# A change to a kernel

A Trainium2 kernel in raw Bass. Each change is traced through the code before it is run; then its result is given, and at the end why.

## The inputs

From the reference program:

~~~python
kernel_name = 'mk_hybrid_d1_jaxref_r4_18c4ee'
~~~

The reference program's inputs, by name, type and shape:

~~~text
L0_attn_a_x: float32 [16, 512, 256]
L0_attn_a_Wq: float32 [256, 256]
L0_attn_a_Wk: float32 [256, 256]
L0_attn_a_Wv: float32 [256, 256]
L0_attn_a_Wo: float32 [256, 256]
L0_attn_b_Wq: float32 [256, 256]
L0_attn_b_bq: float32 [256]
L0_attn_b_Wk: float32 [256, 256]
L0_attn_b_bk: float32 [256]
L0_attn_b_Wv: float32 [256, 256]
L0_attn_b_bv: float32 [256]
L0_attn_b_Wf: float32 [16, 256]
L0_attn_b_bf: float32 [16]
L0_attn_b_Wo: float32 [256, 256]
L0_attn_b_bo: float32 [256]
L0_ffn_router_w: float32 [64, 256]
L0_ffn_w_gate: float32 [64, 256, 192]
L0_ffn_w_up: float32 [64, 256, 192]
L0_ffn_w_down: float32 [64, 192, 256]
L0_ffn_ws_gate_up: float32 [256, 384]
L0_ffn_ws_down: float32 [192, 256]
~~~

## The kernel

This version passes the check below. Parts that the changes do not touch are left out, as marked.

~~~python
import math
import numpy as np
def wait(eng, sem, value):
    if not isinstance(value, int) or value > 0:
        eng.wait_ge(sem, value)
def passed_by(eng, passed):
    eng.sem_inc(passed, 1)
def walk(eng, total, trip, look_back, stages):
    deepest = max(lag for lag, _ in stages)
    lead = trip * -(-(deepest + look_back) // trip)
    def step(s, k, peeled):
        for lag, stage in stages:
# ... lines 13 to 35 left out
def attention_project(nc, dram, x_in, wq, wk, wv, const, ahead):
# ... lines 37 to 41 left out
    P, D, H, DK = 128, 256, 16, 16
    TPB, TRIP = 4, 8
    FILL_ROW = 32
    S = TPB * P
    SEQS = 16
    TILES = SEQS * TPB
    HALF = DK // 2
    with ExitStack() as ctx:
        def sb(name, shape, dt=fp32):
            return ctx.enter_context(nc.sbuf_tensor("a1_" + name, shape, dt))
        def pb(name, shape, dt=fp32):
            return ctx.enter_context(nc.psum_tensor("a1_" + name, shape, dt))
        def sem(name):
            return nc.alloc_semaphore("a1_" + name)
# ... lines 56 to 69 left out
        shift = sb("shift", [P, TPB, 1])
# ... lines 71 to 83 left out
        w_turned, w_copied, setup = sem("w_turned"), sem("w_copied"), sem("setup")
# ... lines 85 to 128 left out
        def _(pool):
# ... lines 130 to 135 left out
            def inverse_deviation(n, k):
                j, u = k % TPB, k % 2
                pool.wait_ge(mv_done, n + 1)
                nc.gpsimd.tensor_tensor(var_eps[:, u], mean_var[:, j, 1:2], eps[:], ALU.add).then_inc(ve_done, 1)
# ... lines 140 to 146 left out
            def rotated(n, k):
# ... lines 148 to 150 left out
                nc.gpsimd.tensor_tensor(qk[:, u, :], rot_cos[:, u, :], rot_sin[:, u, :], ALU.add).then_inc(qk_done, 1)
            walk(pool, TILES, TRIP, TRIP, [(0, inverse_deviation), (4, rotated), (6, scale_high)])
        @block.vector
        def _(dve):
# ... lines 155 to 163 left out
            def centre(n, k):
# ... lines 165 to 167 left out
                nc.vector.tensor_scalar(shift[:, j], mean_var[:, j, 0:1], rstd[:, j], -1.0, ALU.mult, ALU.mult).then_inc(shift_done, 1)
            def rotate(n, k):
# ... lines 170 to 178 left out
                for part in range(2):
                    dims = slice(part * HALF, (part + 1) * HALF)
                    sin_b = sin[:, j, dims].rearrange("p (o d) -> p o d", o=1).to_broadcast([P, 2 * H, HALF])
# ... lines 182 to 191 left out
        def _(act):
            for i in range(6):
                act.wait_ge(w_turned, i + 1)
                dst = w_qk[:, :, i * P:(i + 1) * P] if i < 4 else w_v[:, :, (i - 4) * P:(i - 3) * P]
                nc.scalar.activation(dst, ps_t[i % 2][:, 0:2, :], ACT.Copy).then_inc(w_copied, 1)
            def normalise(n, k):
# ... lines 198 to 200 left out
                nc.scalar.activation(xn[:, j, :], xt[:, k, :], ACT.Identity, bias=shift[:, j], scale=rstd[:, j]).then_inc(xn_done, 1)
            def evacuate_x(n, k):
# ... lines 203 to 205 left out
                nc.scalar.activation(xnT[:, u], ps_x[:], ACT.Copy).then_inc(xnT_done, 1)
                if isinstance(n, int) and n < len(ahead) / 2:
                    for held, source in ahead[2 * n:2 * n + 2]:
                        act.dma_start(held, source).then_inc(ahead_loaded, 16)
            def evacuate_v(n, k):
# ... lines 211 to 214 left out
                nc.scalar.activation(v[:, k // TPB, j, :], ps_v[u][:], ACT.Copy).then_inc(v_copied, 1)
            def high(n, k):
# ... lines 217 to 220 left out
                nc.scalar.activation(parts[:, k // TPB, 0, :, j * P:(j + 1) * P], ps_t[u][:], ACT.Copy).then_inc(high_done, 1)
            def middle(n, k):
                j, u = k % TPB, k % 2
                act.wait_ge(rest_done, n + 1)
                nc.scalar.activation(parts[:, k // TPB, 1, :, j * P:(j + 1) * P], rest[:, u, :].rearrange("p (g t) -> p g t", g=4), ACT.Copy,
                                     scale=REST_SCALE).then_inc(mid_done, 1)
            walk(act, TILES, TRIP, TRIP, [(1, normalise), (7, middle), (2, evacuate_x), (3, evacuate_v), (5, high)])
            act.wait_ge(ahead_loaded, 16 * len(ahead))
        @block.tensor
        def _(pe):
            pe.wait_ge(ident_in, 16)
            for i in range(6):
                if i % 2 == 0:
                    pe.wait_ge(w_in[i // 2], 16)
                wait(pe, w_copied, i - 1)
# ... lines 236 to 238 left out
            pe.wait_ge(w_copied, 6)
# ... lines 240 to 265 left out
def attention_mix(nc, dram, x_in, x_out, const):
# ... lines 267 to 271 left out
    P, D, H, DK, S = 128, 256, 16, 16, 512
    SEQS, QT = 16, S // P
    PAIRS = H // 2
    PERIOD = 2 * PAIRS
    TOTAL = SEQS * PAIRS
    HALF = H // 2
# ... lines 278 to 280 left out
    L_TURN, L_S, L_MIX, L_OCOPY, L_OTURN = 1, 5, 7, 8, 10
    L_ATT, L_OUT, L_STORE = (10, 12), (11, 13), 14
    def turns_in_order(order, total):
        at, n = {}, 0
        for s in range(total):
            for name, lag, every, phase in order:
                if 0 <= s - lag < TOTAL and (s - lag) % every == phase:
                    at[name, s] = n
# ... lines 289 to 299 stand in the diff
        def pb(name, shape, dt=fp32):
            return ctx.enter_context(nc.psum_tensor("a2_" + name, shape, dt))
        def sem(name):
            return nc.alloc_semaphore("a2_" + name)
        woT = sb("woT", [P, 2, D])
# ... lines 305 to 310 left out
        xr = [sb(f"xr{u}", [P, QT, D]) for u in range(2)]
# ... lines 312 to 314 left out
        m_parts = sb("m_parts", [2 * HALF, 2, S], fp16)
# ... lines 316 to 318 left out
        att = sb("att", [P, 2, QT, D])
        attT = sb("attT", [P, 2, 4, P])
        xo = sb("xo", [P, 2, 2, D])
        ps_m = [pb(f"ps_m{u}", [P, S]) for u in range(M_RING)]
        ps_s = [pb(f"ps_s{u}", [P, S]) for u in range(S_RING)]
        ps_o = pb("ps_o", [P, S])
        w_turned, w_copied, fill_set = sem("w_turned"), sem("w_copied"), sem("fill_set")
        rows_set = sem("rows_set")
        va_zeroed, va_ones = sem("va_zeroed"), sem("va_ones")
        first_loaded = [[sem(f"first_loaded{u}{f}") for f in range(2)] for u in range(2)]
        v_loaded, va_done, pool_passed = sem("v_loaded"), sem("va_done"), sem("pool_passed")
        xr_loaded = [sem(f"xr_loaded{u}") for u in range(2)]
# ... lines 331 to 337 stand in the diff
            def __init__(self, base, k):
                self.base, self.k = base, k
                self.p, self.u = k % PAIRS, k // PAIRS % 2
            def count(self, per_pair, extra):
                return self.base * PERIOD * per_pair + self.k * per_pair + extra
            def ahead(self, pairs):
                return Pair(self.base, self.k + pairs)
        def turn_of(table, per_period, name, step):
            if isinstance(step.base, int):
                return table.get((name, PERIOD * step.base + step.k), -1)
            first = table[name, PERIOD + step.k]
            assert table[name, TOTAL - 2 * PERIOD + step.k] - first == (TOTAL // PERIOD - 3) * per_period
            return step.base * per_period + (first - per_period)
        def m_turn(name, step):
            return turn_of(M_AT, M_PERIOD, name, step)
        def s_turn(name, step):
            return turn_of(S_AT, S_PERIOD, name, step)
# ... lines 355 to 363 stand in the diff
                for lag, stage in stages:
                    if peeled and not 0 <= PERIOD * base + k - lag < TOTAL:
                        continue
                    stage(Pair(base, k - lag), Pair(base, k))
            for base in range(unrolled):
                for k in range(PERIOD):
                    step(base, k, True)
            with eng.Fori(unrolled, TOTAL // PERIOD) as base:
                for k in range(PERIOD):
                    step(base, k, False)
            for k in range(deepest):
                step(TOTAL // PERIOD, k, True)
        @block.sync
        def _(sp):
            def load_qk(b, u, f):
                for to, source in operands(dram["parts"], qs[u], ks[u], b, f):
                    sp.dma_start(to, source).then_inc(first_loaded[u][f], 16)
# ... lines 381 to 387 stand in the diff
            def sequence(seq, b, u, last):
                before = seq.ahead(-PAIRS)
                first = isinstance(b, int) and b == 0
                if first:
                    load_m(seq, u, 0)
                if not last:
                    scores_read(before, 0)
# ... lines 395 to 397 left out
                if not first:
                    load_m(seq, u, 0)
                wait(sp, va_done, b)
                sp.dma_start(vs[:], x_rows(dram["v"], b)).then_inc(v_loaded, 16)
                if not last:
# ... lines 403 to 409 stand in the diff
            for u in range(2):
                sp.wait_ge(const["parts_stored"][u], 16 * SEQS // 2)
            for b in range(4):
                sequence(Pair(b // 2, b % 2 * PAIRS), b, b % 2, False)
# ... lines 414 to 418 left out
            for q in range(2):
                sp.wait_ge(stored[q], 16)
            sp.dma_start(const["ahead_x"][:].rearrange("p (t d) -> p t d", d=D), x_rows(x_out, 0)).then_inc(const["ahead_loaded"], 16)
        @block.gpsimd
        def _(pool):
# ... lines 424 to 433 left out
            def split(n, step):
# ... lines 435 to 437 left out
                pool.wait_ge(m_drained, m_turn("max7", n) + 1)
                passed_by(pool, pool_passed)
                nc.gpsimd.tensor_copy(high[:], row_max[:, group % 2]).then_inc(high_set, 1)
                pool.wait_ge(high_set, quarter(n))
                passed_by(pool, pool_passed)
                nc.gpsimd.tensor_copy(high_low[:, :, :, 0, :], high[:]).then_inc(high_wide, 1)
                pool.wait_ge(high_wide, quarter(n))
                nc.gpsimd.tensor_tensor(high_low[:, :, :, 1, :], row_max[:, group % 2], high_low[:, :, :, 0, :], ALU.subtract).then_inc(low_set, 1)
            def load_odd(n, step):
# ... lines 447 to 453 stand in the diff
                    pool.dma_start(qs[n.u][row:row + 1, f * 4:(f + 1) * 4, :], m_parts[at:at + 4, f, :]).then_inc(m_odd_loaded[f], 16)
            def spread(n, step):
                if n.p != 0:
                    return
                pool.wait_ge(v_loaded, eighth(n, 16))
                wait(pool, pv_done, n.count(2, -2 * PAIRS))
                passed_by(pool, pool_passed)
                for t in range(QT):
                    last = nc.gpsimd.tensor_copy(heads_of(n.u)[:, t, :, 0:DK], vs[:, t, :].rearrange("p (h d) -> p h d", d=DK))
                last.then_inc(va_done, 1)
            def quarter(n):
# ... lines 465 to 479 stand in the diff
                for i in range(2):
                    last = nc.tensor.transpose(ps_s[0][:, (2 * c + i) * P:(2 * c + i + 1) * P], wo_rows[:, i, c * P:(c + 1) * P], ident[:])
            last.then_inc(w_turned, 1)
            def max_products(t):
                def stage(n, step):
                    u = n.u
                    if n.p % 4 == 0 and t == 0:
                        wait(pe, first_loaded[u][n.p // 4], 16 * 4 * SLOTS * (n.base + u))
                    names = [f"max{2 * t + e}" for e in range(2)]
                    wait(pe, m_drained, m_turn(names[1], step) + 1 - M_RING)
                    for e in range(2):
                        rows = slice(EDGE * e, EDGE * e + PART_ROWS)
                        nc.tensor.matmul(m_bank(names[e], step)[:], qs[u][rows, n.p, t * P:(t + 1) * P], ks[u][rows, n.p, :],
                                         start=True, stop=True).then_inc(m_filled, 1)
                return stage
# ... lines 495 to 516 stand in the diff
                                         start=True, stop=True).then_inc(s_filled, 1)
                return stage
            def mix_values(second):
                def stage(n, step):
                    t = 2 * (n.k % 2) + second
                    group = n.k // 2
                    if t == 0:
                        pe.wait_ge(s_drained, s_turn("score7", n.ahead(1 + L_S)) + 1)
                        wait(pe, o_copied, n.base * (PERIOD // 2) + group)
                        if n.p == 0:
                            pe.wait_ge(va_done, n.base * 2 + n.k // PAIRS + 1)
                    h0 = 4 * (n.p // 2)
                    for j in range(4):
                        last = nc.tensor.matmul(ps_o[VW * j:VW * (j + 1), :], va[n.u][:, t, (h0 + j) * VW:(h0 + j + 1) * VW],
                                                probs[:, group % 2, j, t, :], start=t == 0, stop=t == QT - 1)
                    last.then_inc(pv_done, 1)
                return stage
            def turn_output(n, step):
# ... lines 535 to 537 left out
                pe.wait_ge(o_copied, n.base * (PERIOD // 2) + group + 1)
                wait(pe, m_drained, m_turn("output", step) + 1 - M_RING)
                bank = m_bank("output", step)
                for t in range(QT):
                    last = nc.tensor.transpose(bank[:, t * P:(t + 1) * P], o_sb[:, group % 2, t * P:(t + 1) * P], ident[:])
                last.then_inc(m_filled, 1)
            def turn_att(q):
                def stage(n, step):
# ... lines 546 to 552 stand in the diff
                            at = (2 * t + c) * P
                            last = nc.tensor.transpose(bank[:, at:at + P], att[:, n.u, 2 * q + t, c * P:(c + 1) * P], ident[:])
                    last.then_inc(s_filled, 1)
                return stage
            def project(q):
                def stage(n, step):
# ... lines 559 to 570 stand in the diff
                            (0, max_products(2)), (L_S, scores(2)), (L_MIX, mix_values(0)), (0, max_products(3)), (L_S, scores(3)),
                            (L_ATT[0], turn_att(0)), (L_ATT[1], turn_att(1)), (L_OUT[0], project(0)), (L_OUT[1], project(1))])
        @block.vector
        def _(dve):
            def maxima(t):
                def stage(n, step):
                    for e in range(2):
                        name = f"max{2 * t + e}"
# ... lines 579 to 592 stand in the diff
                group = n.k // 2
                dve.wait_ge(m_filled, m_turn("output", step) + 1)
                heads = m_bank("output", step)[:].rearrange("p (t j w) -> p t j w", t=QT, w=VW)
                nc.vector.reciprocal(rden[:, group % 2], heads[:, :, :, DK]).then_inc(rden_done, 1)
                dve.wait_ge(rden_done, n.base * (PERIOD // 2) + group + 1)
                h0 = 4 * (n.p // 2)
# ... lines 599 to 617 stand in the diff
            nc.scalar.activation(woT[:], ps_s[0][:].rearrange("p (c a) -> p c a", c=2), ACT.Copy).then_inc(w_copied, 1)
            act.wait_ge(fill_set, 1)
            for k in range(2):
                act.wait_ge(const["parts_stored"][k], 16 * SEQS // 2)
            for e in range(2):
                at = slice(EDGE * e + FILL_ROW, EDGE * (e + 1))
                source = fill[at, :].rearrange("p (g t) -> p g t", g=1).to_broadcast([EDGE - FILL_ROW, PAIRS, S])
                nc.scalar.activation(ks[1][at, :, :], source, ACT.Copy).then_inc(rows_set, 1)
            def exponentials(i):
                def stage(n, step):
                    group, j, t = n.k // 2, 2 * (n.k % 2) + i % 2, i // 2
                    if j == 0:
                        wait(act, pv_done, n.count(2, t + 1 - 2 * QT))
                    name = f"score{i}"
# ... lines 632 to 637 stand in the diff
                group = n.k // 2
                act.wait_ge(pv_done, n.count(2, 2))
                wait(act, m_filled, m_turn("output", n.ahead(L_OTURN - 4)) + 1)
                nc.scalar.activation(o_sb[:, group % 2, :], ps_o[:], ACT.Copy).then_inc(o_copied, 1)
            def copy_att(q):
                def stage(n, step):
                    if n.p != PAIRS - 1:
                        return
# ... lines 646 to 653 stand in the diff
    fp32, bf16 = mybir.dt.float32, mybir.dt.bfloat16
    ALU, ACT, AX = mybir.AluOpType, mybir.ActivationFunctionType, mybir.AxisListType
    P, D, T, E, SF, CAP = 128, 256, 8192, 64, 192, 128
    SR = SF - P
    TILES, TPR = T // P, 4
    ROUNDS, S = TILES // TPR, TPR * P
# ... lines 660 to 666 left out
    L_NORM, L_LOGITS, L_GATE = 1, 2, 3
# ... lines 668 to 672 left out
    STEPS = shared_at(ROUNDS - 1) + 3
    with ExitStack() as ctx:
        def sb(name, shape, dt=fp32):
            return ctx.enter_context(nc.sbuf_tensor(f"{tag}f_" + name, shape, dt))
        def pb(name, shape, dt=fp32):
            return ctx.enter_context(nc.psum_tensor(f"{tag}f_" + name, shape, dt))
        def sem(name):
            return nc.alloc_semaphore(f"{tag}f_" + name)
# ... lines 681 to 692 left out
        def in_early(names, shape):
            nonlocal at
            n = math.prod(shape)
            view = early[:, at:at + n].rearrange(f"p ({names}) -> p {names}", **dict(zip(names.split(), shape)))
# ... lines 697 to 699 left out
        ahead = tag == "m1"
# ... lines 701 to 726 left out
        xr = sb("xr", [P, 2, TPR, D])
        xo = sb("xo", [P, 2, TPR, D])
# ... lines 729 to 733 left out
        setup, w_turned, w_copied, pad_stored = (sem(n) for n in ("setup", "w_turned", "w_copied", "pad_stored"))
        x_loaded = [sem(f"x_loaded{k}") for k in range(XB)]
        xr_loaded = [sem(f"xr_loaded{k}") for k in range(2)]
        row_stored = [sem(f"row_stored{k}") for k in range(RB)]
        stored = const[tag + "_shared_stored"]
# ... lines 739 to 746 left out
        gated, tanh_done, swish_done, h_done, down_done, down_copied, added = (sem(n) for n in (
            "gated", "tanh_done", "swish_done", "h_done", "down_done", "down_copied", "added"))
        block = ctx.enter_context(nc.Block(no_gpsimd_drain=True))
        def x_of(s):
            return const["ahead_x"][:].rearrange("p (t d) -> p t d", d=D) if ahead and s == 0 else x[:, s % XB]
# ... lines 752 to 762 left out
        def _(sp):
# ... lines 764 to 769 left out
            def load_residual(r):
                wait(sp, stored[r % 2], 16 * (r // 2))
                sp.dma_start(xr[:, r % 2], rounds_of(x_in, r)).then_inc(xr_loaded[r % 2], 16)
# ... lines 773 to 775 left out
            def store(r):
                sp.wait_ge(added, 2 * (r + 1))
                sp.dma_start(rounds_of(x_out, r), xo[:, r % 2]).then_inc(stored[r % 2], 16)
# ... lines 779 to 806 left out
        def _(pool):
# ... lines 808 to 816 left out
            def inverse_deviation(s):
                pool.wait_ge(mv_done, TPR * (s + 1))
                nc.gpsimd.tensor_tensor(var_eps[:, s % 2], mean_var[:, s % 2, :, 1:2], eps[:].rearrange("p (t o) -> p t o", o=1).to_broadcast([P, TPR, 1]),
                                        ALU.add).then_inc(ve_done, 1)
# ... lines 821 to 834 left out
            def add(r):
                pool.wait_ge(xr_loaded[r % 2], 16 * (r // 2 + 1))
                for q in range(2):
                    half = xo[:, r % 2, 2 * q:2 * q + 2, :]
                    pool.wait_ge(down_copied, 2 * r + q + 1)
                    nc.gpsimd.tensor_tensor(half, half, xr[:, r % 2, 2 * q:2 * q + 2, :], ALU.add).then_inc(added, 1)
            in_turn([(lambda i: i, inverse_deviation, ROUNDS), (lambda i: i + L_GATE, gates, ROUNDS), (lambda r: shared_at(r) + 1, add, ROUNDS)])
        @block.vector
        def _(dve):
            dve.wait_ge(w_turned, 1)
            nc.vector.tensor_copy(rwT[:], ps_x[:, :, 0:E]).then_inc(w_copied, 1)
            dve.wait_ge(w_turned, 2)
            nc.vector.tensor_copy(along[:], ps_l[:, 0:P]).then_inc(w_copied, 1)
            dve.wait_ge(w_copied, 2)
            nc.vector.tensor_scalar(up_to[:], along[:], spare_row[:], None, ALU.is_ge).then_inc(w_copied, 1)
            nc.vector.tensor_scalar(past[:], along[:], spare_row[:], None, ALU.is_lt).then_inc(w_copied, 1)
            def statistics(s):
                if ahead and s == 0:
                    dve.wait_ge(const["ahead_loaded"], 16)
                else:
                    dve.wait_ge(x_loaded[s % XB], 16 * (s // XB + 1 - (ahead and s % XB == 0)))
# ... lines 856 to 871 left out
            def shift(s):
# ... lines 873 to 878 left out
            def pick(s):
# ... lines 880 to 883 left out
                nc.vector.tensor_reduce(total[:, s % 2], picked[:, s % 2], AX.X, ALU.add).then_inc(total_done, 1)
                dve.wait_ge(total_done, s + 1)
                nc.vector.reciprocal(total[:, s % 2], total[:, s % 2]).then_inc(recip_done, 1)
            def hidden(r):
# ... lines 888 to 890 left out
                nc.vector.scalar_tensor_tensor(whole, whole, 1.0, ps_h[0][:], ALU.add, ALU.mult).then_inc(swish_done, 1)
# ... lines 892 to 896 left out
                nc.vector.scalar_tensor_tensor(rest, rest, 1.0, ps_h[2][0:SR, :], ALU.add, ALU.mult).then_inc(swish_done, 1)
# ... lines 898 to 925 left out
            nc.vector.scalar_tensor_tensor(number[:], ps_x[:, 0, 0:E], float(P), count[:], ALU.mult, ALU.add).then_inc(number_done, 1)
# ... lines 927 to 929 left out
            for out in (slots, slots_f):
                nc.vector.scalar_tensor_tensor(out[:], number[:], float(-P), empty[:], ALU.add, ALU.add).then_inc(slots_done, 1)
            dve.wait_ge(slots_done, 2)
        @block.scalar
        def _(act):
            act.preload_act_table_set("exp_and_others")
            def normalise(s):
# ... lines 937 to 941 left out
            def keep(q):
                def stage(s):
                    act.wait_ge(x_was_turned, 2 * s + q + 1)
                    wait(act, gated, 3 * (s - XT + 1))
                    nc.scalar.activation(x_turned[:, kept_at(s), :, 2 * q * P:2 * (q + 1) * P], ps_x[:], ACT.Copy).then_inc(x_kept, 1)
# ... lines 947 to 957 left out
            def copy_down(r):
                wait(act, stored[r % 2], 16 * (r // 2))
# ... lines 960 to 963 left out
                for q in range(2):
                    nc.scalar.activation(xo[:, r % 2, 2 * q:2 * q + 2, :], ps_d[q][:], ACT.Copy).then_inc(down_copied, 1)
            def copy_rise(k):
                act.wait_ge(rise_ready, k + 1)
                wait(act, place_ready, k - 1)
                nc.scalar.activation(rise[:, k % 2], ps_x[0:E].rearrange("p c t -> p (c t)"), ACT.Copy).then_inc(rise_done, 1)
# ... lines 970 to 972 left out
        def _(pe):
# ... lines 974 to 977 left out
            pe.wait_ge(w_copied, 4)
            pe.wait_ge(setup, 8)
            def turn_x(q):
                def stage(s):
                    pe.wait_ge(xn_done, TPR * s + 2 * q + 2)
                    wait(pe, x_kept, 2 * s + q)
                    for t in range(2):
                        for c in range(2):
                            last = nc.tensor.transpose(ps_x[:, c, t * P:(t + 1) * P], row[:, s % RB, 2 * q + t, c * P:(c + 1) * P], ident[:])
                    last.then_inc(x_was_turned, 1)
# ... lines 988 to 1003 left out
                def stage(r):
                    if i == 0:
                        pe.wait_ge(x_kept, 2 * (r + 1))
                        wait(pe, swish_done, 2 * (r - 1) + 1)
                    else:
                        wait(pe, h_done, 2 * (r - 1) + i)
                    for c in range(2):
                        last = nc.tensor.matmul(ps_h[i][:], w_gu[:, c, i, :], x_turned[:, kept_at(r), c, :], start=c == 0, stop=c == 1)
                    last.then_inc(gated, 1)
# ... lines 1013 to 1067 left out
def moe_experts(nc, tag, dram, x_out, const):
# ... lines 1069 to 1073 left out
    P, D, T, E, F = 128, 256, 8192, 64, 192
    PAIRS, C = E // 2, 2
    CD = 2 * F // P
    HALF = P // 2
    DK, H, VF, TERMS, FAR, NO_EXP = 16, 16, 256 + 16, 3, -1e30, -1e4
    WB, XB, YB, DB = len(const["w_buffers"]), 8, 4, 6
    slots, slots_f = const["slots"], const["slots_f"]
    L_SAME, L_TURN, L_GU, L_TURN_H, L_DOWN, L_SCATTER = 2, 3, 4, 5, 6, 7
    with ExitStack() as ctx:
        def sb(name, shape, dt=fp32):
            return ctx.enter_context(nc.sbuf_tensor(f"{tag}e_" + name, shape, dt))
        def pb(name, shape, dt=fp32):
            return ctx.enter_context(nc.psum_tensor(f"{tag}e_" + name, shape, dt))
        def sem(name):
            return nc.alloc_semaphore(f"{tag}e_" + name)
# ... lines 1089 to 1117 left out
        (masks_done, w_turned, w_copied) = (sem(n) for n in ("masks_done", "w_turned", "w_copied"))
# ... lines 1119 to 1142 left out
        def _(pool):
            def gather(j):
                def stage(i):
                    k = i % XB
                    if j == 0:
                        wait(pool, h_done, 2 * (i - XB + 1))
                    pool.indirect_dma_start(xg[:, k, j, :], None, dram["rows"][:, :],
                                            bass.IndirectOffsetOnAxis(slots[:, 2 * i + j:2 * i + j + 1], 0)).then_inc(gathered[k], 16)
                return stage
            def scatter_first(i):
# ... lines 1153 to 1157 left out
                pool.indirect_dma_start(x_out[:, :], bass.IndirectOffsetOnAxis(slots[:, 2 * i:2 * i + 1], 0), y[:, i % YB, 0, :], None,
                                        compute_op=ALU.add).then_inc(scattered[0], 16)
            def scatter_second(i):
# ... lines 1161 to 1163 left out
                pool.indirect_dma_start(x_out[:, :], bass.IndirectOffsetOnAxis(slots_1[:, i:i + 1], 0), y[:, i % YB, 1, :], None,
                                        compute_op=ALU.add).then_inc(scattered[1], 16)
# ... lines 1166 to 1169 left out
        def _(pe):
# ... lines 1171 to 1182 left out
                def stage(i):
                    if j == 0:
                        wait(pe, w_loaded[i % WB], 48 * (i // WB))
                        pe.wait_ge(xT_done, i + 1)
                    wait(pe, h_done, 2 * (i - 1) + j + 1)
                    for c in range(C):
                        last = nc.tensor.matmul(ps_h[j][:], xgT[:, i % 2, j, c, :], w_gu[i % WB][:, j, :, c, :], start=c == 0, stop=c == C - 1)
                    last.then_inc(h_ready, 1)
# ... lines 1191 to 1216 left out
            def turn_b_weights(i):
                if i < 2:
                    pe.wait_ge((xT_done, hT_done)[i], PAIRS)
                wait(pe, w_copied, i - 1)
                bank = (ps_x, ps_t)[i % 2]
# ... lines 1222 to 1232 left out
        def _(act):
            def copy_x(i):
                act.wait_ge(x_turned, i + 1)
                wait(act, h_ready, 2 * (i - 1))
                nc.scalar.activation(xgT[:, i % 2], ps_x[:], ACT.Copy).then_inc(xT_done, 1)
            def silu(j):
                def stage(i):
                    act.wait_ge(h_ready, 2 * i + j + 1)
                    wait(act, h_done, 2 * (i - 2) + j + 1)
                    nc.scalar.activation(act_g[:, i % 2, j, :], ps_h[j][:, 0, :], ACT.Silu).then_inc(silu_done, 1)
                return stage
            def copy_h(i):
                act.wait_ge(h_turned, i + 1)
                wait(act, y0_ready, i - 1)
                nc.scalar.activation(hT[:, i % 2].rearrange("p c q -> p (c q)"), ps_t[:].rearrange("p a b q -> p (a b q)")[:, 0:CD * P], ACT.Copy).then_inc(hT_done, 1)
            def copy_second(i):
                act.wait_ge(y1_ready, i + 1)
                wait(act, scattered[1], 16 * (i - YB + 1))
                nc.scalar.activation(y[:, i % YB, 1, :], ps_y1[:], ACT.Copy).then_inc(y1_done, 1)
            in_turn([(L_DOWN, copy_second), (L_TURN, copy_x), (L_GU, silu(0)), (L_GU, silu(1)), (L_TURN_H, copy_h)])
            def keep_b_weights(i):
                act.wait_ge(w_turned, i + 1)
                bank = (ps_x, ps_t)[i % 2]
                if i < 3:
                    nc.scalar.activation(b_w[i][:].rearrange("p (c a) -> p c a", c=2), bank[:].rearrange("p c r a -> p c (r a)"), ACT.Copy).then_inc(w_copied, 1)
                elif i == 3:
                    nc.scalar.activation(b_w[3][:].rearrange("p (c a) -> p c a", c=2)[:, :, 0:D], bank[:].rearrange("p c r a -> p c (r a)"),
                                         ACT.Copy).then_inc(w_copied, 1)
# ... lines 1261 to 1297 left out
                def stage(i):
                    e = 2 * i + j
                    dve.wait_ge(silu_done, e + 1)
                    wait(dve, h_turned, i - 1)
                    nc.vector.scalar_tensor_tensor(h[:, i % 2, j, :], act_g[:, i % 2, j, :], xg[:, i % XB, j, D + e:D + e + 1], ps_h[j][:, 1, :],
                                                   ALU.mult, ALU.mult).then_inc(h_done, 1)
# ... lines 1304 to 1336 left out
def forget_attention(nc, x_in, x_out, const):
# ... lines 1338 to 1342 left out
    P, D, H, DK, B = 128, 256, 16, 16, 8
    STEPS, COLS, GROUPS = 16, 8, 64
# ... lines 1345 to 1348 left out
    ROWS, HALVES, PAIR = 4, 2, 2
    HOLD = 18
    RAMP = 8
    L_NORM, L_TURN, L_VF, L_LOGS, L_FEED, L_PHI, L_UPTO, L_EXPAND, L_S, L_PV, L_OUT, L_ADD = 1, 2, 3, 4, 6, 7, 8, 10, 11, 12, 13, 14
    def place(h):
        return h % 8 // PAIR * 4 + h // 8 * PAIR + h % PAIR
    with ExitStack() as ctx:
        def sb(name, shape, dt=fp32):
            return ctx.enter_context(nc.sbuf_tensor("b_" + name, shape, dt))
        def pb(name, shape, dt=fp32):
            return ctx.enter_context(nc.psum_tensor("b_" + name, shape, dt))
        def sem(name):
            return nc.alloc_semaphore("b_" + name)
        xo = sb("xo", [P, B, D])
# ... lines 1363 to 1390 left out
        spread = sb("spread", [P, 2, H, STEPS, COLS])
# ... lines 1392 to 1394 left out
        att = sb("att", [P, 2, D])
# ... lines 1396 to 1398 left out
        ps_s = [pb(f"ps_s{u}", [P, HALVES, PAIR * P]) for u in range(ROWS)]
# ... lines 1400 to 1403 left out
        stored = const["x3_stored"]
# ... lines 1405 to 1426 left out
        def _(sp):
# ... lines 1428 to 1430 left out
            def store(n):
                sp.wait_ge(added, n + 1)
                sp.dma_start(group_rows(x_out, n), xo[:, n % B, :]).then_inc(stored[n % B], 16)
# ... lines 1434 to 1455 left out
                def stage(n):
                    if r == 0:
                        pool.wait_ge(decay_done, n + 1)
                    wait(pool, weight_done, ROWS * (n - 2) + r + 1)
                    heads = slice(4 * r, 4 * r + 4)
                    nc.gpsimd.tensor_tensor(spread[:, n % 2, heads].rearrange("p h t c -> p (h t) c"),
                                            decay[:, n % 3, heads].rearrange("p h (t o) -> p (h t) o", o=1).to_broadcast([P, 4 * STEPS, COLS]),
                                            own[:].rearrange("p (o t) -> p o t", o=1).to_broadcast([P, 4, P]), ALU.mult).then_inc(spread_done, 1)
# ... lines 1464 to 1467 left out
        def _(dve):
# ... lines 1469 to 1475 left out
            def normalise(n):
# ... lines 1477 to 1507 left out
                def stage(n):
                    if r == 0:
                        dve.wait_ge(s_ready, n + 1)
                        wait(dve, o_ready, n - 1)
                    dve.wait_ge(spread_done, ROWS * n + r + 1)
                    heads = slice(4 * r, 4 * r + 4)
                    nc.vector.tensor_tensor(weight[:, n % 2, heads, :], ps_s[r][:].rearrange("p h (j t) -> p (h j) t", t=P),
                                            spread[:, n % 2, heads].rearrange("p h t c -> p h (t c)"), ALU.mult).then_inc(weight_done, 1)
# ... lines 1516 to 1524 left out
            def add(n):
# ... lines 1526 to 1532 left out
        def _(act):
# ... lines 1534 to 1552 left out
            def exponentials(n):
                blk = n % SG
                act.wait_ge(p_ready, n + 1)
                nc.scalar.activation(r_qk[:, n % 2, :], ps_p[:], ACT.Relu, bias=minus_b[:, blk:blk + 1], scale=-1.0).then_inc(r_done, 1)
                act.wait_ge(r_done, n + 1)
                wait(act, phi_done, n - 1)
                if blk < HALVES:
                    for j in range(PAIR):
                        last = nc.scalar.activation(e_qk[:, n % 2, j, :], r_qk[:, n % 2, :], ACT.Exp, bias=no_exp[:, j:j + 1], scale=-1.0)
                else:
                    last = nc.scalar.activation(e_qk[:, n % 2, 0, :], r_qk[:, n % 2, :], ACT.Exp, scale=-1.0)
                last.then_inc(e_done, 1)
# ... lines 1565 to 1575 left out
            def copy_output(n):
# ... lines 1577 to 1579 left out
            def copy_att(n):
                act.wait_ge(att_turned, n + 1)
                wait(act, out_ready, n - 1)
                nc.scalar.activation(attT[:, n % 2], out_bank(n)[:, 0:2, :], ACT.Copy).then_inc(attT_done, 1)
# ... lines 1584 to 1669 left out
def held_constants(nc, ctx, a):
    from concourse import mybir
    fp32 = mybir.dt.float32
    P, D, E, SF, STEPS = 128, 256, 64, 192, 16
    held, ahead = {}, []
    def hold(name, shape):
        held[name] = ctx.enter_context(nc.sbuf_tensor("held_" + name, shape, fp32))
# ... lines 1677 to 1709 left out
    for name, n in (("b_first_rows", P), ("b_terms", D + STEPS + D)):
        held[name] = ctx.enter_context(nc.sbuf_tensor("held_" + name, [P, n], mybir.dt.bfloat16))
# ... lines 1712 to 1714 left out
def program(nc, a):
# ... lines 1716 to 1718 left out
    P, D, T, E, SEQS, S = 128, 256, 8192, 64, 16, 512
# ... lines 1720 to 1724 left out
    split = {"parts": scratch("parts", (SEQS, 12, P, S), fp16), "v": scratch("v", (T, D))}
# ... lines 1726 to 1745 left out
    with nc.cleanup_on_exit(), ExitStack() as ctx:
        held, ahead = held_constants(nc, ctx, a)
        landing = {name: [nc.alloc_semaphore(f"{name}{k}") for k in range(2)] for name in (
            "parts_stored", "x1_stored", "m1_shared_stored", "m2_shared_stored")}
        landing["x3_stored"] = [nc.alloc_semaphore(f"x3_stored{k}") for k in range(8)]
# ... lines 1751 to 1766 left out
def constants():
    P, S, DK, T = 128, 512, 16, 8192
# ... lines 1769 to 1773 left out
    step, col = p // 8, p % 8
# ... lines 1775 to 1803 left out
~~~

## The check

Each version is built for the chip and then run in the instruction-level simulator with its race detector on. The run must end, and the outputs must be finite and agree with the reference within bounds. A version can fail by a data race, a semaphore race, a deadlock, NaN or inf, wrong values, a read of memory that it has not written, or a refusal by the build. The simulator fills memory that was never written with NaN and refuses most reads of bytes that still belong to an earlier tile.

## Change 1, to the kernel above

~~~diff
--- before.py
+++ after.py
@@ -289,11 +289,11 @@
                     n += 1
         return at
     M_RING, S_RING = 4, 3
-    M_ORDER = ([(f"max{i}", 0, 1, 0) for i in range(2)] + [("shift", L_TURN, 4, 3)] + [(f"max{i}", 0, 1, 0) for i in range(2, 4)]
-               + [("output", L_OTURN, 2, 1)] + [(f"max{i}", 0, 1, 0) for i in range(4, 8)] + [(f"out{q}", L_OUT[q], PAIRS, PAIRS - 1) for q in range(2)])
-    S_ORDER = [(f"score{i}", L_S, 1, 0) for i in range(8)] + [(f"att{q}", L_ATT[q], PAIRS, PAIRS - 1) for q in range(2)]
+    M_ORDER = [(f"max{i}", 0, 1, 0) for i in range(4)] + [("output", L_OTURN, 2, 1)] + [(f"max{i}", 0, 1, 0) for i in range(4, 8)]
+    S_ORDER = ([(f"score{i}", L_S, 1, 0) for i in range(2)] + [("shift", L_TURN, 4, 3)] + [(f"score{i}", L_S, 1, 0) for i in range(2, 8)]
+               + [(f"att{q}", L_ATT[q], PAIRS, PAIRS - 1) for q in range(2)] + [(f"out{q}", L_OUT[q], PAIRS, PAIRS - 1) for q in range(2)])
     M_AT, S_AT = turns_in_order(M_ORDER, TOTAL + 16), turns_in_order(S_ORDER, TOTAL + 16)
-    M_PERIOD, S_PERIOD = 2 * (8 * PAIRS + 2 + PAIRS // 2 + 2), 2 * (8 * PAIRS + 2)
+    M_PERIOD, S_PERIOD = 2 * (8 * PAIRS + PAIRS // 2), 2 * (8 * PAIRS + 2 + 2 + 2)
     with ExitStack() as ctx:
         def sb(name, shape, dt=fp32):
             return ctx.enter_context(nc.sbuf_tensor("a2_" + name, shape, dt))
@@ -331,7 +331,7 @@
         m_even_loaded, m_odd_loaded = ([sem(f"m_{e}_loaded{f}") for f in range(2)] for e in ("even", "odd"))
         m_filled, m_drained, s_filled, s_drained = sem("m_filled"), sem("m_drained"), sem("s_filled"), sem("s_drained")
         high_set, high_wide, low_set = sem("high_set"), sem("high_wide"), sem("low_set")
-        pv_done, o_copied, rden_done = sem("pv_done"), sem("o_copied"), sem("rden_done")
+        pv_done, o_copied, rden_done, added = sem("pv_done"), sem("o_copied"), sem("rden_done"), sem("added")
         stored = const["x1_stored"]
         block = ctx.enter_context(nc.Block(no_gpsimd_drain=True))
         class Pair:
@@ -355,9 +355,12 @@
         def m_bank(name, step):
             s = step.k if not isinstance(step.base, int) else PERIOD * step.base + step.k
             return ps_m[M_AT[name, s if isinstance(step.base, int) else PERIOD + s] % M_RING]
+        def s_place(name, step):
+            return S_AT[name, PERIOD * step.base + step.k if isinstance(step.base, int) else PERIOD + step.k] % S_PERIOD
         def s_bank(name, step):
-            s = step.k if not isinstance(step.base, int) else PERIOD * step.base + step.k
-            return ps_s[S_AT[name, s if isinstance(step.base, int) else PERIOD + s] % S_RING]
+            return ps_s[s_place(name, step) % S_RING]
+        def s_free(name, step):
+            return s_turn(name, step) + 1 - (S_RING if s_place(name, step) >= S_PERIOD % S_RING else S_PERIOD % S_RING)
         def walk_pairs(eng, stages, unrolled=1):
             deepest = max(lag for lag, _ in stages)
             def step(base, k, peeled):
@@ -381,7 +384,7 @@
             def scores_read(seq, f):
                 wait(sp, s_filled, s_turn("score7", seq.ahead(4 * f + 3 + L_S)) + 1)
             def load_m(seq, u, f):
-                wait(sp, m_drained, m_turn("shift", seq.ahead(4 * f + 3 + L_TURN)) + 1)
+                wait(sp, s_drained, s_turn("shift", seq.ahead(4 * f + 3 + L_TURN)) + 1)
                 for r in range(2):
                     row, at = PART_ROWS + r, r * 4
                     sp.dma_start(qs[u][row:row + 1, f * 4:(f + 1) * 4, :], m_parts[at:at + 4, f, :]).then_inc(m_even_loaded[f], 16)
@@ -403,7 +406,7 @@
                     scores_read(before, 1)
                     load_qk(b + 1, 1 - u, 1)
                 load_m(seq, u, 1)
-                wait(sp, m_drained, m_turn("out1", before.ahead(-1 + L_OUT[1])) + 1)
+                wait(sp, added, seq.base * 4 + 2 * u - 2)
                 sp.dma_start(xr[u][:], x_rows(x_in, b)).then_inc(xr_loaded[u], 16)
             def x_rows(t, b):
                 return t[bass.ds(b * S, S), :].rearrange("(t p) d -> p t d", p=P)
@@ -447,7 +450,7 @@
                 if n.k % 4 != 3:
                     return
                 f = n.p // 4
-                pool.wait_ge(m_drained, m_turn("shift", step) + 1)
+                pool.wait_ge(s_drained, s_turn("shift", step) + 1)
                 passed_by(pool, pool_passed)
                 for r in range(2):
                     row, at = EDGE + PART_ROWS + r, HALF + r * 4
@@ -465,15 +468,26 @@
                 return n.base * (PERIOD // 4) + n.k // 4 + 1
             def eighth(n, per):
                 return n.base * (PERIOD // PAIRS * per) + (n.k // PAIRS + 1) * per
+            def residual(q):
+                def stage(n, step):
+                    if n.p != PAIRS - 1:
+                        return
+                    pool.wait_ge(s_drained, s_turn(f"out{q}", n.ahead(L_OUT[q])) + 1)
+                    if q == 0:
+                        pool.wait_ge(xr_loaded[n.u], n.base * 16 + n.k // PERIOD * 16 + 16)
+                    passed_by(pool, pool_passed)
+                    nc.gpsimd.tensor_tensor(xo[:, q], xo[:, q], xr[n.u][:, 2 * q:2 * q + 2, :], ALU.add).then_inc(added, 1)
+                return stage
             def store(q):
                 def stage(n, step):
                     if n.p != PAIRS - 1:
                         return
-                    pool.wait_ge(m_drained, m_turn(f"out{q}", n.ahead(L_OUT[q])) + 1)
+                    pool.wait_ge(added, eighth(n, 2) - 1 + q)
                     row = n.base * (2 * S) + (n.k // PAIRS) * S + q * 2 * P
                     pool.dma_start(x_out[bass.ds(row, 2 * P), :].rearrange("(t p) d -> p t d", p=P), xo[:, q]).then_inc(stored[q], 16)
                 return stage
-            walk_pairs(pool, [(L_TURN, split), (L_TURN, load_odd), (L_S, spread), (L_OUT[0] + 1, store(0)), (L_OUT[1] + 1, store(1))])
+            walk_pairs(pool, [(L_TURN, split), (L_TURN, load_odd), (L_S, spread), (L_OUT[0] + 1, residual(0)), (L_OUT[0] + 1, store(0)),
+                              (L_OUT[1] + 1, residual(1)), (L_OUT[1] + 1, store(1))])
         @block.tensor
         def _(pe):
             for c in range(2):
@@ -495,22 +509,22 @@
             def turn_shift(n, step):
                 if n.p % 4 != 3:
                     return
+                pe.wait_ge(w_copied, 1)
                 pe.wait_ge(low_set, n.base * (PERIOD // 4) + n.k // 4 + 1)
-                wait(pe, m_drained, m_turn("shift", step) + 1 - M_RING)
-                bank = m_bank("shift", step)
+                wait(pe, s_drained, s_free("shift", step))
+                bank = s_bank("shift", step)
                 for t in range(QT):
                     last = nc.tensor.transpose(bank[0:2 * HALF, t * P:(t + 1) * P], high_low[:, t].rearrange("p e r g -> p (e r g)"), ident[:])
-                last.then_inc(m_filled, 1)
+                last.then_inc(s_filled, 1)
             def scores(t):
                 def stage(n, step):
                     u = n.u
                     if n.p % 4 == 0 and t == 0:
                         f = n.p // 4
-                        pe.wait_ge(w_copied, 1)
                         pe.wait_ge(m_even_loaded[f], n.base * 64 + n.k // PAIRS * 32 + 32)
                         pe.wait_ge(m_odd_loaded[f], n.base * 64 + n.k // PAIRS * 32 + 32)
                     names = [f"score{2 * t + e}" for e in range(2)]
-                    wait(pe, s_drained, s_turn(names[1], step) + 1 - S_RING)
+                    wait(pe, s_drained, s_free(names[1], step))
                     for e in range(2):
                         rows = slice(EDGE * e, EDGE * e + PART_ROWS + SHIFT_ROWS)
                         nc.tensor.matmul(s_bank(names[e], step)[:], ks[u][rows, n.p, t * P:(t + 1) * P], qs[u][rows, n.p, :],
@@ -546,7 +560,7 @@
                     if n.p != PAIRS - 1:
                         return
                     pe.wait_ge(m_drained, m_turn("output", n.ahead(L_OTURN)) + 1)
-                    wait(pe, s_drained, s_turn(f"att{q}", step) + 1 - S_RING)
+                    wait(pe, s_drained, s_free(f"att{q}", step))
                     bank = s_bank(f"att{q}", step)
                     for t in range(2):
                         for c in range(2):
@@ -559,12 +573,12 @@
                     if n.p != PAIRS - 1:
                         return
                     pe.wait_ge(s_drained, s_turn(f"att{q}", n.ahead(L_ATT[q])) + 1)
-                    wait(pe, m_drained, m_turn(f"out{q}", step) + 1 - M_RING)
-                    bank = m_bank(f"out{q}", step)
+                    wait(pe, s_drained, s_free(f"out{q}", step))
+                    bank = s_bank(f"out{q}", step)
                     for t in range(2):
                         for c in range(2):
                             last = nc.tensor.matmul(bank[:, t * D:(t + 1) * D], attT[:, q, 2 * t + c, :], woT[:, c, :], start=c == 0, stop=c == 1)
-                    last.then_inc(m_filled, 1)
+                    last.then_inc(s_filled, 1)
                 return stage
             walk_pairs(pe, [(0, max_products(0)), (L_S, scores(0)), (L_MIX + 1, mix_values(1)), (L_TURN, turn_shift), (0, max_products(1)), (L_S, scores(1)),
                             (L_OTURN, turn_output),
@@ -579,14 +593,6 @@
                         dve.wait_ge(m_filled, m_turn(name, step) + 1)
                         nc.vector.tensor_reduce(row_max[:, n.k // 4 % 2, t, e, n.p % 4:n.p % 4 + 1], m_bank(name, step)[:], AX.X, ALU.max).then_inc(m_drained, 1)
                 return stage
-            def copy_shift(n, step):
-                if n.p % 4 != 3:
-                    return
-                f = n.p // 4
-                dve.wait_ge(m_filled, m_turn("shift", step) + 1)
-                wait(dve, m_even_loaded[f], n.base * 64 + n.k // PAIRS * 32)
-                wait(dve, m_odd_loaded[f], n.base * 64 + n.k // PAIRS * 32)
-                nc.vector.tensor_copy(m_parts[:, f, :], m_bank("shift", step)[0:2 * HALF, :]).then_inc(m_drained, 1)
             def normalise(n, step):
                 if n.p % 2 != 1:
                     return
@@ -599,19 +605,7 @@
                 dst = att[:, n.u, :, h0 * DK:(h0 + 4) * DK].rearrange("p t (j d) -> p t j d", d=DK)
                 over = rden[:, group % 2].rearrange("p t (j o) -> p t j o", o=1).to_broadcast([P, QT, 4, DK])
                 nc.vector.tensor_tensor(dst, heads[:, :, :, 0:DK], over, ALU.mult).then_inc(m_drained, 1)
-            def residual(q):
-                def stage(n, step):
-                    if n.p != PAIRS - 1:
-                        return
-                    dve.wait_ge(m_filled, m_turn(f"out{q}", step) + 1)
-                    if q == 0:
-                        dve.wait_ge(xr_loaded[n.u], n.base * 16 + n.k // PERIOD * 16 + 16)
-                    wait(dve, stored[q], n.base * 32 + n.k // PAIRS * 16)
-                    out = m_bank(f"out{q}", step)[:].rearrange("p (t d) -> p t d", d=D)
-                    nc.vector.tensor_tensor(xo[:, q], out, xr[n.u][:, 2 * q:2 * q + 2, :], ALU.add).then_inc(m_drained, 1)
-                return stage
-            walk_pairs(dve, [(0, maxima(0)), (L_TURN, copy_shift), (0, maxima(1)), (L_OTURN, normalise), (0, maxima(2)), (0, maxima(3)),
-                             (L_OUT[0], residual(0)), (L_OUT[1], residual(1))], unrolled=2)
+            walk_pairs(dve, [(0, maxima(0)), (0, maxima(1)), (L_OTURN, normalise), (0, maxima(2)), (0, maxima(3))], unrolled=2)
         @block.scalar
         def _(act):
             act.wait_ge(w_turned, 1)
@@ -632,6 +626,14 @@
                     act.wait_ge(s_filled, s_turn(name, step) + 1)
                     nc.scalar.activation(probs[:, group % 2, j, t, :], s_bank(name, step)[:], ACT.Exp, scale=DK ** -0.5).then_inc(s_drained, 1)
                 return stage
+            def copy_shift(n, step):
+                if n.p % 4 != 3:
+                    return
+                f = n.p // 4
+                act.wait_ge(s_filled, s_turn("shift", step) + 1)
+                wait(act, m_even_loaded[f], n.base * 64 + n.k // PAIRS * 32)
+                wait(act, m_odd_loaded[f], n.base * 64 + n.k // PAIRS * 32)
+                nc.scalar.activation(m_parts[:, f, :], s_bank("shift", step)[0:2 * HALF, :], ACT.Copy).then_inc(s_drained, 1)
             def copy_output(n, step):
                 if n.p % 2 != 1:
                     return
@@ -646,8 +648,17 @@
                     act.wait_ge(s_filled, s_turn(f"att{q}", step) + 1)
                     nc.scalar.activation(attT[:, q], s_bank(f"att{q}", step)[:].rearrange("p (a b) -> p a b", b=P), ACT.Copy).then_inc(s_drained, 1)
                 return stage
-            walk_pairs(act, [(L_S, exponentials(i)) for i in range(2)] + [(L_OCOPY, copy_output)]
-                       + [(L_S, exponentials(i)) for i in range(2, 8)] + [(L_ATT[0], copy_att(0)), (L_ATT[1], copy_att(1))])
+            def copy_out(q):
+                def stage(n, step):
+                    if n.p != PAIRS - 1:
+                        return
+                    act.wait_ge(s_filled, s_turn(f"out{q}", step) + 1)
+                    wait(act, stored[q], n.base * 32 + n.k // PAIRS * 16)
+                    nc.scalar.activation(xo[:, q], s_bank(f"out{q}", step)[:].rearrange("p (t d) -> p t d", d=D), ACT.Copy).then_inc(s_drained, 1)
+                return stage
+            walk_pairs(act, [(L_S, exponentials(i)) for i in range(2)] + [(L_TURN, copy_shift), (L_OCOPY, copy_output)]
+                       + [(L_S, exponentials(i)) for i in range(2, 8)] + [(L_ATT[0], copy_att(0)), (L_ATT[1], copy_att(1))]
+                       + [(L_OUT[0], copy_out(0)), (L_OUT[1], copy_out(1))])
 def moe_front(nc, tag, dram, x_in, x_out, const):
     from concourse import mybir
     from contextlib import ExitStack
~~~

### Trace

1. Hunks in order.
 - Orders: `M_ORDER` keeps the maxima and "output"; "shift" and "out" move to `S_ORDER`. `M_PERIOD` becomes 2*(64+4)=136 and `S_PERIOD` 2*(64+6)=140.
 - New semaphore `added`.
 - `s_place`, `s_bank` and `s_free`: banks of `ps_s` by place in the period.
 - SP: `load_m` waits `s_drained`; the `xr` load waits `added`.
 - Pool: `load_odd` waits `s_drained`; new `residual` adds in SBUF into `xo`; `store` waits `added`.
 - PE: shift and out use `s_bank`, `s_free` and `s_filled`; the `w_copied` wait moves to `turn_shift`.
 - DVE loses `copy_shift` and `residual`.
 - ACT gains `copy_shift` and `copy_out`.

2. Is the bank rule right when 140 is no multiple of 3? 140%3=2. A turn T has place T%140. Every lag is at most 13, so from step 16 on all kinds run and 140 turns fall in each period. The loop's place (table at `PERIOD + step.k`, mod 140) therefore equals that of the true turn. The last places 137, 138, 139 use banks 2, 0, 1.
 - Place 0 follows 138 in bank 0, distance 2. Place 1 follows 139, distance 2. Place 2 follows 137, distance 5. Later places have distance 3.
 - `s_free` gives T+1-2 for places 0 and 1, and T+1-3 from place 2 on. Place 2 is merely stricter than needed.

3. Score pairs wait only for `names[1]`. With it at place 2, the wait covers turns to T-3, and `names[0]` at place 1 needs (T-1)-2=T-3. At place 1, the wait covers to T-2, more than place 0's need of T-3. At place 0, `names[0]` is place 139 and needs T-4, while T-2 is covered. At place 3, T-3 is covered and T-6 needed. Every awaited turn was issued earlier, so the pair cannot wait on itself.

4. Does issue order match turn order?
 - PE: scores(0), turn_shift, scores(1), scores(2), scores(3), att0, att1, out0, out1. `S_ORDER` lists score0-1, shift, score2-7, att, out.
 - ACT: exponentials 0-1, copy_shift, copy_output, exponentials 2-7, copy_att, copy_out. `copy_output` touches no S count.
 - For M, PE gives max 0-3, output, max 4-7, and DVE's walk has normalise after maxima(1).
 Only PE increments the filled counts; ACT alone increments `s_drained` and DVE alone `m_drained`. 136%4=0 keeps the M ring aligned.

5. First trips. Shift for n=3 issues at step 4: turn 0, place 0, `ps_s[0]`; `s_free` is -1 and skipped. That bank held the turned `wo_rows`, and `pe.wait_ge(w_copied, 1)` now stands ahead of it. Scores at step 5 take turns 1-8; turns 1 and 2 use banks 1 and 2, with a threshold of 0. In a middle period, shift falls at k=0,4,8,12, att at 1,9 and 3,11, out at 2,10 and 4,12. All table keys exist at 16+k. SP's largest key is 16+16=32, again a shift step. The last steps reach 128+13, inside the table's 144.

6. What ordering left with DVE's `copy_shift`? DVE overwrites `row_max` of group g at group g+2. Could Pool still be reading it? Pool's `low_set` for g is awaited by PE's `turn_shift` at step 4g+4, and max products of step 4g+8 follow on PE. Their `m_filled` is what DVE awaits, so the order holds transitively.
 `high_low` is rewritten by the next `split` only after `load_odd` waited `s_drained` for the shift, which implies the transposes are over.
 `m_parts` is overwritten after both `m_even_loaded` and `m_odd_loaded` waits moved along with `copy_shift`. For k=0, n.k=-1 gives base*64-32, the earlier sequences' loads.

7. Rows of `qs[u]`: both loads wait for `s_drained` through the shift turn. ACT's earlier exponentials were drained first, so the scores of the sequence two back have finished reading.
 `att[n.u]` is rewritten two sequences later after an "output" turn on `m_filled`, which follows turn_att on PE. `attT[:, q]` is rewritten after the next att turn, which follows project(q).

8. `xo` and `xr`. `copy_out` writes `xo[:, q]` after `stored[q]` reached 16 times the earlier sequences, and after `s_filled`. Pool `residual` waits for the out turn on `s_drained`, one step later, and for `xr_loaded`: at base 1, n.k=-9 gives 16-16+16=16, the first load of slot 0.
 `added` counts 1 then 2 per sequence. `store` awaits `eighth(n, 2) - 1 + q`; for sequence 0 that is 1 and 2. SP awaits base*4+2u-2 = 2b-2, which means sequences 0 to b-2 are added, exactly the former user of `xr[u]`. For b=0 the value is -2 and skipped.

9. Legality. Pool's add has only SBUF operands, `xo[:, q]` and `xr[n.u][:, 2 * q:2 * q + 2, :]`, both [128,2,256]. The Trainium skill, on PSUM, bars GpSimd there, and ACT's copy takes the data out first. `copy_out` views 512 columns as [2,256]. `copy_shift` moves [16,512] into an fp16 SBUF slice, so the 4-byte rule for PSUM writes does not arise. Transposes write rows 0-15 and only those are read. Project's second `start` clears bits after the first half is complete, with no later accumulation into that half.

10. Could the new waits close a cycle? PE's shift at s waits for Pool's split, which waits for max7 of s-1 on DVE; DVE does not wait on the S bank. ACT reaches copy_shift after scores(0), already issued, and its load waits concern the preceding sequence. SP waits `added` for b-2, done on Pool at step 8b+5, after passing the shift of step 8b+8; that work is older. Pool's residual at 8b+19 awaits out0 of 8b+18, and `xr` for b was requested after 8b+8. `copy_out` awaits a store from the sequence before. No cycle appears.

11. One oddity: DVE's walk had `unrolled=2`, ACT's has 1. In ACT's first loop trip, base=1, k=2, n.k=-9, so `copy_out` waits stored[q] for 32-32=0, as a register value that `wait` does not skip. A threshold of 0 is already met, and the value is never negative (next is 16 at k=10). The Trainium skill does not say that such a wait is refused. It is correct in value, and stays a small residual risk, as does the one extra semaphore: the total allocated lies in omitted lines.

12. Weighing: bank reuse, counts, moved waits and removed orderings all agree. The riskiest new access is the write into a wrapped S bank at places 0 and 1, closed by `S_PERIOD % S_RING` in `s_free`. Next is ACT overwriting `xo`, closed by `wait(act, stored[q], ...)`. The forecast is that the version passes.

Verdict before the run: it passes the check (chance of passing: 84 in 100).

### Result

The version passed the check. It also gave the right result on a Trainium2 chip.

## Why change 1 passed

A near version failed with a data race:

~~~text
PsumBankConflict: PSUM bank conflict (core 0): PE WRITE(a2_ps_s0) and the earlier Activation READ(a2_ps_s0) both use PSUM bank 4, partitions 0-31, and nothing orders them: the earlier instruction is Activation instruction #353 and engine PE is only synchronized with Activation instructions through #352.
Prior Instruction I-5499 : ACT Activation wait:S[a2_w_turned]>=1 out=[dt.float32@a2_woT_set:[[512, 128], [1, 512]]] in=[dt.float32@a2_ps_s0_set:[[512, 128], [1, 512]], 0, 1, 0] func=ActivationFunctionType.Copy  update:S[a2_w_copied]++1
[cut]
~~~

From that version to this one (the hunks that bear on the fault; 3 others are left out):

~~~diff
--- before.py
+++ after.py
@@ -507,6 +510,7 @@
                 if n.p % 4 != 3:
                     return
+                pe.wait_ge(w_copied, 1)
                 pe.wait_ge(low_set, n.base * (PERIOD // 4) + n.k // 4 + 1)
-                wait(pe, s_drained, s_turn("shift", step) + 1 - S_RING)
+                wait(pe, s_drained, s_free("shift", step))
                 bank = s_bank("shift", step)
                 for t in range(QT):
@@ -518,9 +522,8 @@
                     if n.p % 4 == 0 and t == 0:
                         f = n.p // 4
-                        pe.wait_ge(w_copied, 1)
                         pe.wait_ge(m_even_loaded[f], n.base * 64 + n.k // PAIRS * 32 + 32)
                         pe.wait_ge(m_odd_loaded[f], n.base * 64 + n.k // PAIRS * 32 + 32)
                     names = [f"score{2 * t + e}" for e in range(2)]
-                    wait(pe, s_drained, s_turn(names[1], step) + 1 - S_RING)
+                    wait(pe, s_drained, s_free(names[1], step))
                     for e in range(2):
                         rows = slice(EDGE * e, EDGE * e + PART_ROWS + SHIFT_ROWS)
~~~

The easiest place to break is the first turn in the S ring. "shift" has joined `S_ORDER`, so at step 4 `turn_shift` takes turn 0, in `ps_s[0]`, one step before the first scores. That bank held the turned `wo_rows`, which ACT reads into `woT`.

The drained wait gives no protection: for turn 0 `s_free` is 0+1-2=-1, and `wait` skips it. `low_set` comes from Pool, which awaits DVE, so neither orders PE after that ACT read. `pe.wait_ge(w_copied, 1)` at the head of `turn_shift` does.

In the near version that wait stood only in `scores`, which runs later. The message names PE's write to `a2_ps_s0` and Activation #353, whose out is `a2_woT_set` and whose update is `a2_w_copied`; PE was synchronized only through #352. The PE instruction is cut, so the first transpose of `turn_shift` is likely. In the kernel before the change, scores were the first to refill `ps_s[0]`, and they held that wait.

The deciding rule, that two engines on one bank and quadrant need an order, is the message's, and the Trainium skill's PSUM page states it too. The wrap at 140%3=2 is kept right by `S_PERIOD % S_RING` in `s_free`; that line removed alone was not run.

The trace in hindsight. The forecast was right. Step 5 decided it: it placed the first shift at turn 0 in `ps_s[0]`, gave `s_free` as -1 and skipped.

Its value, "`s_free` is -1", is right. Place 0 is below 140%3=2, so the subtrahend is 2 and 0+1-2=-1; with the near version's 3 it is -2. Recounted so, step 5's -1 is the value of this version and stands. Either value is skipped.

The pass settles step 11's doubts: a register wait for 0 was accepted, and one more semaphore fitted, though the total lies in left-out lines. The chip run also gave the right result.

To carry over. When a tile moves to another PSUM ring and becomes the first writer of a bank that setup work used, check that the wait for that setup read stands ahead of the new first writer, since ring waits are skipped on the first turns.
